# A change to a kernel

A Trainium2 kernel in Tile. Each change is traced through the code before it is run; then its result is given, and at the end why.

## The kernel

This version passes the check below. Parts that the changes do not touch are left out, as marked.

~~~python
import struct
from contextlib import ExitStack
import concourse.bass as bass
import concourse.tile as tile
from concourse import mybir
from concourse.bass import ds
from concourse.masks import make_identity
from concourse._compat import with_exitstack
F32 = mybir.dt.float32
BF16 = mybir.dt.bfloat16
I32 = mybir.dt.int32
U16 = mybir.dt.uint16
# ... lines 13 to 15 left out
PSUM = bass.MemoryType.PSUM
# ... lines 17 to 20 left out
P = 128
# ... lines 22 to 25 left out
def common_path(
# ... lines 27 to 39 left out
    bd: bass.AP,
    out: bass.AP,
    odd: bass.AP,
):
    nc = tc.nc
    N, C = x.shape
# ... lines 46 to 49 left out
    HID = W1.shape[1]
    NX = Wg.shape[1]
    KC = C // P
    KH = HID // P
    EPS = 1e-5
    SLOPE = 0.2
    NB = -(-N // P)
# ... lines 57 to 60 left out
    ND, NC, WIN = 14, 4, 40
    NR = WIN - ND
    NS = NC * P
    T = ND + NC
# ... lines 65 to 76 stand in the diff
    dram = ctx.enter_context(tc.tile_pool(name="scratch", bufs=1, space=DRAM))
    dram4 = ctx.enter_context(tc.tile_pool(name="scratch4", bufs=4, space=DRAM))
    table = dram.tile([N, TW], F32, name="table")
    keys = dram.tile([NWIN, WIN], I32, name="keys")
    by_expert = dram.tile([SPARE + P, RW], F32, name="by_expert")
    ident = const.tile([P, P], F32, name="ident")
    make_identity(nc, ident)
    iota_s = const.tile([P, NS], F32, name="iota_s")
# ... lines 85 to 87 left out
    iota_p = const.tile([P, 1], F32, name="iota_p")
    nc.gpsimd.iota(iota_p, pattern=[[0, 1]], base=0, channel_multiplier=1,
                   allow_small_or_imprecise_dtypes=True)
    slot_of = const.tile([P, NC], F32, name="slot_of")
    nc.gpsimd.iota(slot_of, pattern=[[P, NC]], base=0, channel_multiplier=1,
                   allow_small_or_imprecise_dtypes=True)
    before = const.tile([P, P], F32, name="before")
    nc.vector.tensor_scalar(before, iota_r, iota_p, None, op0=ALU.is_gt)
    ones = const.tile([P, P], F32, name="ones")
    nc.vector.memset(ones, 1.0)
# ... lines 98 to 103 stand in the diff
    blank = const.tile([P, RW], F32, name="blank")
    nc.gpsimd.memset(blank, 0.0)
    nc.gpsimd.memset(blank[:, RW - 1:], float(N))
    first_f = const.tile([P, NB + 1], F32, name="first_f")
    nc.gpsimd.iota(first_f[:, 0:1], pattern=[[0, 1]], base=0, channel_multiplier=KS,
                   allow_small_or_imprecise_dtypes=True)
    first = const.tile([P, NB + 1], I32, name="first")
    nc.gpsimd.iota(first[:, 0:1], pattern=[[0, 1]], base=0, channel_multiplier=KS)
    cnt = const.tile([P, NB], F32, name="cnt")
    late = const.tile([P, NB, 2], F32, name="late")
    bad = const.tile([P, 3], F32, name="bad")
    src_term = const.tile([P, NB, 2 * H, 3], BF16, name="src_term")
    def rows_of(b):
        return min(P, N - b * P)
    def rsqrt(pool, o, var, name):
        n = list(var.shape)
        ve = pool.tile(n, F32, name=name + "ve")
        nc.vector.tensor_scalar(ve, var, EPS, None, op0=ALU.add)
        gi = pool.tile(n, I32, name=name + "gi")
        nc.vector.tensor_single_scalar(gi, ve.bitcast(I32), 1, op=ALU.logical_shift_right)
        nc.vector.tensor_scalar(gi, gi, -1.0, float(0x5F375A00), op0=ALU.mult, op1=ALU.add)
        g = gi.bitcast(F32)
        sq = pool.tile(n, F32, name=name + "sq")
        for it in range(3):
            nc.vector.tensor_mul(sq, g, g)
            nc.vector.scalar_tensor_tensor(sq, sq, -0.5, ve, op0=ALU.mult, op1=ALU.mult)
            nc.vector.scalar_tensor_tensor(o if it == 2 else g, sq, 1.5, g, op0=ALU.add, op1=ALU.mult)
    def thirds(o, v, pool, name):
        piece = pool.tile([3, v.shape[-1]], BF16, name=name, bufs=1)
        for i in range(3):
# ... lines 134 to 136 left out
            else:
                nc.vector.scalar_tensor_tensor(o, piece, ident[:3, i:i + 1], o, op0=ALU.mult, op1=ALU.add)
            if i < 2:
                nc.vector.tensor_sub(v, v, piece)
    with ExitStack() as edges:
        edges.enter_context(tc.manual_schedule())
        plan = []
# ... lines 144 to 150 stand in the diff
        pfix = edges.enter_context(tc.tile_pool(name="pfix", bufs=1, space=PSUM))
        ps2 = edges.enter_context(tc.tile_pool(name="eps2", bufs=2, space=PSUM))
        pff = edges.enter_context(tc.tile_pool(name="pff", bufs=3, space=PSUM))
        fix = pfix.tile([P, 512], F32, name="fix")
# ... lines 155 to 157 left out
        sp = pre.enter_context(tc.tile_pool(name="sort", bufs=1))
        wp = pre.enter_context(tc.tile_pool(name="projw", bufs=3))
        gpool = pre.enter_context(tc.tile_pool(name="projg", bufs=3))
# ... lines 161 to 163 left out
        def load_edges(name, v, fill):
            t = sp.tile([P, ES], I32, name=name)
# ... lines 166 to 170 left out
        if E > E0 * P:
            with nc.allow_non_contiguous_dma(reason="under 128 edges"):
# ... lines 173 to 175 left out
        w_sb = sp.tile([P, KC, TW], F32, name="w_sb")
        nc.scalar.dma_start(out=w_sb[:, :, :HC], in_=W.rearrange("(k p) c -> p k c", p=P))
        a_bc = sp.tile([P, 2 * D], F32, name="a_bc")
        nc.scalar.dma_start(out=a_bc, in_=a.partition_broadcast(P))
        bias = sp.tile([P, TW], F32, name="bias")
        nc.scalar.dma_start(out=bias[:, :HC], in_=Wb.partition_broadcast(P))
# ... lines 182 to 185 left out
        filler = sp.tile([P, KS - ES], I32, name="filler")
# ... lines 187 to 192 left out
        def exchange(v, o, d, flip):
# ... lines 194 to 209 left out
            elif r:
# ... lines 211 to 225 left out
        bufs = [key0.bitcast(F32)] + [keyb if i % 2 == 0 else keya for i in range(len(steps))]
# ... lines 227 to 229 left out
        def keep_keys():
            nc.sync.dma_start(out=by_row[:, :ES], in_=bufs[-1].bitcast(I32))
        bias3 = sp.tile([3, TW], BF16, name="bias3")
        sq = sp.tile([P, KC, H], F32, name="sq")
        top = sp.tile([P, H], F32, name="top")
        junk2 = sp.tile([P, D], F32, name="junk2")
        def columns(k):
            v = bias if k == KC else w_sb[:, k, :]
# ... lines 238 to 303 left out
        def n_xn(b):
            xn = node["xn", b] = wp.tile([P, C], F32, name="xn", bufs=4)
            nc.scalar.activation(xn, chunk("xg", b), AF.Identity, bias=nm[:, b:b + 1], scale=rs[:, b:b + 1])
        def n_turn(b):
            pT = node["pT", b] = ps2.tile([P, 512], F32, name="pm")
            xn = node.pop(("xn", b))
            for k in range(KC):
                nc.tensor.transpose(pT[:, k * P:(k + 1) * P], xn[:, k * P:(k + 1) * P], ident)
        def n_turned(b):
            xT = node["xT", b] = wp.tile([P, KC * P], F32, name="xT")
            nc.scalar.copy(xT, node.pop(("pT", b))[:, :KC * P])
        def n_project(b):
            pW = node["pW", b] = pff.tile([P, 512], F32, name="pf")
            xT = node.pop(("xT", b))
            nc.tensor.matmul(pW[:, :TW], ones_bf[:3, :], bias3, start=True, stop=False)
            for k in range(KC):
                nc.tensor.matmul(pW[:, :TW], xT[:, k * P:(k + 1) * P], w_sb[:, k, :],
                                 start=False, stop=(k == KC - 1))
        def n_row(b):
            if b % CH == 0:
                node["tb", b] = gpool.tile([P, CH, TW], F32, name="tb")
            nc.scalar.copy(chunk("tb", b), node.pop(("pW", b))[:, :TW])
        def n_store(b0):
            n = min(NB, b0 + CH) - b0
            tb = node["tb", b0][:, :n]
            nc.scalar.copy(z_all[:, b0:b0 + n, :], tb[:, :, HC + H:])
# ... lines 330 to 348 left out
        for k in range(KC):
            early(0.1, columns, k)
        early(0.2, bound)
        early(0.3, columns, KC)
# ... lines 353 to 356 left out
        for i, (d, flip) in enumerate(steps):
# ... lines 358 to 367 left out
        for j, b in enumerate(range(n4, NB - 1)):
# ... lines 369 to 394 left out
        def weights():
            pre.close()
            wts = edges.enter_context(tc.tile_pool(name="wts", bufs=1))
            wt["w1"] = wts.tile([P, KC, HID], F32, name="w1_sb")
            nc.sync.dma_start(out=wt["w1"], in_=W1.rearrange("(k p) f -> p k f", p=P))
            wt["b1"] = wts.tile([P, KH], F32, name="b1_sb")
            wt["wg"] = wts.tile([P, KH, G], F32, name="wg_sb")
            nc.vector.memset(wt["wg"], 0.0)
            with nc.allow_non_contiguous_dma(reason="small loads"):
                nc.sync.dma_start(out=wt["b1"], in_=b1.rearrange("(j p) -> p j", p=P))
                nc.sync.dma_start(out=wt["wg"][:, :, :NX], in_=Wg.rearrange("(j p) e -> p j e", p=P))
            wt["bg"] = wts.tile([P, NX], F32, name="bg_bc")
            nc.sync.dma_start(out=wt["bg"], in_=bg.partition_broadcast(P))
            wt["wd"] = wts.tile([P, NX * KH * C], F32, name="wd_sb")
            wt["fold"] = wts.tile([P, NX], F32, name="fold")
            nc.vector.memset(wt["fold"], 0.0)
            for g in range(4):
                nc.vector.tensor_add(wt["fold"], wt["fold"], ident[:, g * G:g * G + NX])
        def expert_weights(e):
# ... lines 414 to 422 stand in the diff
        at(3, 81, lambda: thirds(bd3, wt["v"], fw, "bd_p"))
        for e in range(NX):
            at(3 + e, 80, expert_weights, e)
        win, kept, rows, own, sums, res = {}, {}, {}, {}, {}, {}
        def window(b):
            win[b] = kp.tile([P, WIN], I32, name="win")
# ... lines 429 to 432 left out
        def measure(b):
            w = win[b].bitcast(F32)
            mine = kp.tile([P, WIN], F32, name="mine")
            mark = int(0x40000000 + ((b + 1) << 20))
            nc.vector.tensor_scalar(mine, w, of_bits(mark), None, op0=ALU.is_lt, op1=ALU.add,
# ... lines 438 to 452 stand in the diff
            nc.vector.tensor_copy(late[:, b, :], p_o)
            base = late[:, b, 0:1]
            stop = kp.tile([P, 1], F32, name="stop")
            nc.vector.tensor_add(stop, base, over)
            rest_i = kp.tile([P, NR], I32, name="rest_i")
            nc.vector.tensor_single_scalar(rest_i, w[:, ND:], 0xFFFFF, op=ALU.bitwise_and)
            rest = kp.tile([P, NR + 1], F32, name="rest")
            nc.vector.tensor_scalar(rest[:, :NR], rest_i, 8192.0, None, op0=ALU.add)
            nc.vector.tensor_copy(rest[:, NR:], base)
            pick = kp.tile([P, NS], F32, name="pick")
            nc.vector.tensor_scalar(pick, iota_s, base, None, op0=ALU.is_ge)
            nc.vector.scalar_tensor_tensor(pick, iota_s, stop, pick, op0=ALU.is_lt, op1=ALU.mult)
            top_i = kp.tile([P, ND], I32, name="top_i")
            nc.vector.tensor_single_scalar(top_i, w[:, :ND], 13, op=ALU.logical_shift_right)
            loc = kp.tile([P, T], F32, name="loc", bufs=5)
            nc.vector.tensor_scalar(loc[:, :ND], top_i, float(0x20000 + b * P), None, op0=ALU.subtract)
            kept[b].update(loc=loc, rest=rest, pick=pick)
        def judge():
            nc.vector.tensor_scalar(cnt, cnt, float(WIN - 1), None, op0=ALU.is_gt, op1=ALU.max,
                                    accum_out=bad[:, 0:1])
            nc.vector.tensor_scalar(cnt, late[:, :, 1], float(NS), None, op0=ALU.is_gt, op1=ALU.max,
                                    accum_out=bad[:, 1:2])
            p_bad = fix[:1, 488:491]
# ... lines 476 to 481 stand in the diff
            k["pm"] = ps2.tile([P, 512], F32, name="pm")
            pk = k["pm"][:, :NC * (NR + 1)].rearrange("p (c r) -> p c r", c=NC)
            for c in range(NC):
                nc.tensor.matmul(pk[:, c, :], k["pick"][:, c * P:(c + 1) * P], k["rest"], start=True, stop=True)
        def choose(b):
            k = kept[b]
            loc, dsti = k["loc"], k["dsti"]
            pk = k["pm"][:, :NC * (NR + 1)].rearrange("p (c r) -> p c r", c=NC)
            col = kp.tile([P, NC], F32, name="col")
            nc.vector.tensor_sub(col, slot_of, pk[:, :, NR])
            hit = kp.tile([P, NC, NR], F32, name="hit")
# ... lines 493 to 495 left out
            got = kp.tile([P, NC], F32, name="got")
            nc.vector.tensor_reduce(got, hit, AX.X, ALU.add)
            got_i = kp.tile([P, NC], I32, name="got_i")
# ... lines 499 to 501 left out
            nc.vector.tensor_scalar(loc[:, ND:], got_i, -1.0, None, op0=ALU.add)
        def spread(b):
            k = kept[b]
            pl = k.pop("pm")[:T, 512 - P:]
            nc.tensor.transpose(pl, k["loc"], ident)
            lT = kp.tile([T, P], BF16, name="lT")
            nc.scalar.copy(lT, pl)
            lrow = dram4.tile([T, P], BF16, name="lrow")
            nc.sync.dma_start(out=lrow, in_=lT)
            k["lbc"] = kp.tile([P, T * P], BF16, name="lbc")
            nc.sync.dma_start(out=k["lbc"], in_=lrow.rearrange("t p -> (t p)").partition_broadcast(P))
        def compare(b):
            lbc = kept[b]["lbc"]
            nc.vector.tensor_scalar(lbc, lbc, iota_p, None, op0=ALU.is_equal)
        def factors(b):
            k = kept[b]
            k["ps"] = ps2.tile([P, 512], F32, name="pm")
            p_s = k["ps"][:, :T * 2 * H * 3].rearrange("p (t c) -> p t c", t=T)
            lbc = k.pop("lbc")
# ... lines 521 to 523 left out
        def factor_sums(b):
            k = kept[b]
            k["fs"] = ep.tile([P, T, 2 * H], F32, name="fs")
            p_s = k.pop("ps")[:, :T * 2 * H * 3].rearrange("p (t a i) -> p t a i", t=T, i=3)
            nc.vector.tensor_reduce(k["fs"], p_s, AX.X, ALU.add)
        def fetch(b, q):
            wg = gp.tile([P, HT, TW], F32, name="wg")
            seen["latest"] = "wg"
            for t in range(HT):
                nc.gpsimd.indirect_dma_start(
                    out=wg[:, t, :], out_offset=None, in_=table[:, :],
                    in_offset=bass.IndirectOffsetOnAxis(ap=kept[b]["dsti"][:, q * HT + t:q * HT + t + 1], axis=0))
            rows[b, q] = [wg]
# ... lines 537 to 541 left out
        def compare_back(b, q):
            hot = ep.tile([P, HT, P], F32, name="hot", bufs=3)
            nc.vector.tensor_tensor(hot, iota_ps.unsqueeze(1).to_broadcast([P, HT, P]),
                                    kept[b]["loc"][:, q * HT:(q + 1) * HT].unsqueeze(2).to_broadcast([P, HT, P]),
                                    op=ALU.is_equal)
            rows[b, q].append(hot)
        def weigh(b, q):
            wg = rows[b, q][0]
# ... lines 550 to 553 left out
            nc.vector.tensor_mul(fe, kept[b]["fs"][:, ts, :], wg[:, :, HC:])
            nc.vector.tensor_max(p_w, fe[:, :, :H], fe[:, :, H:])
            nc.scalar.copy(wg[:, :, HC:HC + H], p_w)
            wgv = wg[:, :, :HC].rearrange("p t (h d) -> p t h d", d=D)
            nc.vector.tensor_mul(wgv, wgv, p_w.unsqueeze(3).to_broadcast([P, HT, H, D]))
        def add_up(b, q):
            wg, hot = rows.pop((b, q))
            if q == 0:
                sums[b] = ps2.tile([P, HC + H], F32, name="p_a")
            for t in range(HT):
                nc.tensor.matmul(sums[b], hot[:, t, :], wg[:, t, :HC + H],
                                 start=(q == 0 and t == 0), stop=(q * HT + t == T - 1))
# ... lines 566 to 576 stand in the diff
            xo, wo = own[b][:r, 0, :], own.pop(b)[:r, 1, :]
            p_a = sums.pop(b)
            lone = ep.tile([P, 1], F32, name="lone")
            nc.vector.tensor_scalar(lone[:r], p_a[:r, HC:HC + 1], 0.0, None, op0=ALU.is_equal)
            den = ep.tile([P, H], F32, name="den")
            nc.vector.tensor_scalar(den[:r], p_a[:r, HC:], lone[:r], None, op0=ALU.add)
            nc.vector.reciprocal(den[:r], den[:r])
            nc.vector.scalar_tensor_tensor(xo, wo, lone[:r], xo, op0=ALU.mult, op1=ALU.add)
            for h in range(H):
                hs = slice(h * D, (h + 1) * D)
                nc.vector.scalar_tensor_tensor(o[:, hs], p_a[:r, hs], den[:r, h:h + 1], xo[:, hs],
                                               op0=ALU.mult, op1=ALU.add)
# ... lines 589 to 591 left out
        order = fc.tile([P, NX], F32, name="order")
        nc.gpsimd.iota(order, pattern=[[-1, NX]], base=NX, channel_multiplier=0,
                       allow_small_or_imprecise_dtypes=True)
        heads = fc.tile([P, NX], F32, name="heads")
        nc.gpsimd.iota(heads, pattern=[[CAP, NX]], base=0, channel_multiplier=0,
                       allow_small_or_imprecise_dtypes=True)
        count = fc.tile([P, NX], F32, name="count")
        nc.vector.tensor_copy(count, heads)
        done = fc.tile([1, NX], F32, name="done")
# ... lines 601 to 606 stand in the diff
            tc.add_to_no_dep_group(group, ins)
            seen[group] = 1
        def apart(group):
# ... lines 610 to 617 stand in the diff
            pT = pff.tile([P, 512], F32, name="pf")
            for k in range(KC):
                for i, xn in enumerate(xns):
# ... lines 621 to 631 stand in the diff
                for k in range(KC):
                    nc.tensor.matmul(ph[:, :w], wt["w1"][:, k, j * P:(j + 1) * P], xT[:, k, :w],
# ... lines 634 to 640 stand in the diff
            rr, mom = res[k]["rows"], res[k].pop("mom")
            rsqrt(fw, rr[:, :nb, C + 1], mom[:, :nb, 1], "n2")
            nc.vector.scalar_tensor_tensor(rr[:, :nb, C], mom[:, :nb, 0], -1.0, rr[:, :nb, C + 1],
                                           op0=ALU.mult, op1=ALU.mult)
            nc.vector.tensor_copy(rr[:, :nb, C + 3], token[:, bs[0]:bs[0] + nb])
# ... lines 646 to 687 stand in the diff
            lg = res[k]["lg"][:, :nb]
            mx = res[k]["mx"] = fw.tile([P, FB], F32, name="mx")
            nc.vector.tensor_reduce(mx[:, :nb], lg, AX.X, ALU.max)
            nc.vector.tensor_sub(lg, lg, mx[:, :nb].unsqueeze(2).to_broadcast([P, nb, NX]))
        def g_exp(k):
            lg = res[k]["lg"][:, :len(blocks_of(k))]
            nc.scalar.activation(lg, lg, AF.Exp)
        def g_choose(k):
            bs = blocks_of(k)
            nb = len(bs)
            lg, mx = res[k].pop("lg")[:, :nb], res[k].pop("mx")[:, :nb]
            mxb = mx.unsqueeze(2).to_broadcast([P, nb, NX])
            sx = fw.tile([P, FB], F32, name="sx")[:, :nb]
            nc.vector.tensor_reduce(sx, lg, AX.X, ALU.add)
            nc.vector.reciprocal(sx, sx)
            nc.vector.tensor_mul(lg, lg, sx.unsqueeze(2).to_broadcast([P, nb, NX]))
            nc.vector.tensor_reduce(mx, lg, AX.X, ALU.max)
            nc.vector.tensor_copy(res[k]["rows"][:, :nb, C + 2], mx)
            ordb = order.unsqueeze(1).to_broadcast([P, nb, NX])
            nc.vector.tensor_tensor(lg, lg, mxb, op=ALU.is_equal)
            nc.vector.tensor_mul(lg, lg, ordb)
            nc.vector.tensor_reduce(mx, lg, AX.X, ALU.max)
            oh = res[k]["oh"] = fw.tile([P, FB, NX], F32, name="oh")
            r = rows_of(bs[-1])
# ... lines 712 to 716 left out
        def g_count(k):
            nb = len(blocks_of(k))
            ohf = res[k]["oh"][:, :nb].rearrange("p b e -> p (b e)")
            pr = res[k]["pr"] = pff.tile([P, 512], F32, name="pf")
            nc.tensor.matmul(pr[:, :nb * NX], before, ohf, start=True, stop=True)
            nc.tensor.matmul(pr[:, 64:64 + nb * NX], ones, ohf, start=True, stop=True)
        def g_place(k):
            nb = len(blocks_of(k))
            oh, pr = res[k].pop("oh"), res[k].pop("pr")
            p_bef = pr[:, :nb * NX].rearrange("p (b e) -> p b e", e=NX)
            p_tot = pr[:, 64:64 + nb * NX].rearrange("p (b e) -> p b e", e=NX)
            at = fw.tile([P, FB + 1, NX], F32, name="at")
# ... lines 729 to 734 left out
            place = fw.tile([P, FB], F32, name="place")
            nc.vector.tensor_reduce(place[:, :nb], at[:, :nb], AX.X, ALU.add)
            place_i = res[k]["place"] = fw.tile([P, FB], I32, name="place_i")
            nc.vector.tensor_copy(place_i[:, :nb], place[:, :nb])
        def g_send(k):
            place_i, rr = res[k].pop("place"), res[k].pop("rows")
            for i, b in enumerate(blocks_of(k)):
                r = rows_of(b)
                apart("rows")
# ... lines 744 to 746 left out
                distinct(st.ins, "rows")
        def pad_lists():
            end_i = fw.tile([1, NX], I32, name="end_i")
            nc.vector.tensor_copy(end_i, count[:1])
            for e in range(NX):
                _, eo = nc.values_load_multi_w_load_instructions(
                    end_i[:, e:e + 1], engines=[SP], min_val=0, max_val=SPARE - P,
                    skip_runtime_bounds_check_because="a list holds N rows at most")
                st = nc.sync.dma_start(out=by_expert[ds(eo[0], P), :], in_=blank)
                distinct(st.ins, "rows")
        def tabulate(k, n, last):
            if last:
                pad_lists()
            full_i = fw.tile([1, NX], I32, name="full_i")
            nc.vector.tensor_scalar(full_i, count[:1], float(P - 1 if last else 0), None, op0=ALU.add)
            nc.vector.tensor_single_scalar(full_i, full_i, 7, op=ALU.logical_shift_right)
            upto = fw.tile([1, NX + 1], F32, name="upto")
            nc.vector.memset(upto[:, :1], 0.0)
            avail = fw.tile([1, NX], F32, name="avail")
# ... lines 766 to 771 stand in the diff
            nc.vector.tensor_add(done, shift, upto[:, 1:])
            past = fw.tile([1, NMAX, NX + 1], F32, name="past")[:, :n]
            nc.vector.tensor_tensor(past, upto.unsqueeze(1).to_broadcast([1, n, NX + 1]),
                                    iota_s[:1, :n].unsqueeze(2).to_broadcast([1, n, NX + 1]), op=ALU.is_le)
            tab_f = fw.tile([1, 2, NMAX], F32, name="tab_f")[:, :, :n]
            nc.vector.tensor_reduce(tab_f[:, 0, :], past[:, :, 1:], AX.X, ALU.add)
            pickd = fw.tile([1, NMAX, NX], F32, name="pickd")[:, :n]
            nc.vector.tensor_sub(pickd, past[:, :, :NX], past[:, :, 1:])
# ... lines 780 to 786 stand in the diff
                nc.vector.tensor_add(tab_f[:, 1, :], tab_f[:, 1, :], spare)
                nc.vector.tensor_scalar(tab_f[:, 0, :], tab_f[:, 0, :], float(NX - 1), None, op0=ALU.min)
            who = res[k]["who"] = fw.tile([1, NMAX, 2], I32, name="who")
            nc.vector.tensor_scalar(who[:, :n, 0], tab_f[:, 0, :], float(KH * C), None, op0=ALU.mult)
            nc.vector.tensor_scalar(who[:, :n, 1], tab_f[:, 0, :], float(C), None, op0=ALU.mult)
            where = res[k]["where"] = fw.tile([1, NMAX], I32, name="where")
            nc.vector.tensor_scalar(where[:, :n], tab_f[:, 1, :], float(P), None, op0=ALU.mult)
        def w_load(k, t0, nt):
# ... lines 795 to 817 stand in the diff
                who[0:1, t0 + i, 0:1], engines=[PE], min_val=0, max_val=(NX - 1) * KH * C,
                skip_runtime_bounds_check_because=reason)
            _, bo = nc.values_load_multi_w_load_instructions(
                who[0:1, t0 + i, 1:2], engines=[PE], min_val=0, max_val=(NX - 1) * C,
                skip_runtime_bounds_check_because=reason)
            py = res[k]["py", t0, i] = pff.tile([P, 512], F32, name="pf")
            nc.tensor.matmul(py[:, :C], ones_bf[:3, :], bd3[:, ds(bo[0], C)], start=True, stop=False)
            for j in range(KH):
                nc.tensor.matmul(py[:, :C], hT[:, j, i * P:(i + 1) * P],
                                 wt["wd"][:, ds(wo[0] + j * C, C)], start=False, stop=(j == KH - 1))
# ... lines 828 to 835 stand in the diff
        def w_send(k, t0, i):
            apart("out")
            st = nc.gpsimd.indirect_dma_start(
                out=out[:, :], out_offset=bass.IndirectOffsetOnAxis(ap=res[k]["idx", t0][:, i:i + 1], axis=0),
                in_=res[k].pop(("y", t0, i)), in_offset=None, bounds_check=N - 1, oob_is_err=False)
            distinct(st.ins, "out")
        for b in range(NB):
# ... lines 843 to 853 left out
            at(u + 3, 62, owned, b)
            for q in range(3):
                at(u + q, 30, fetch, b, q)
                at(u + q + 1, 48, compare_back, b, q)
# ... lines 858 to 915 stand in the diff
def gat_then_ffn_kernel(
    ctx: ExitStack,
    tc: tile.TileContext,
    x: bass.AP,
# ... lines 920 to 929 left out
    bd: bass.AP,
    out: bass.AP,
):
    keep = ctx.enter_context(tc.tile_pool(name="keep", bufs=1))
    odd = keep.tile([1, 1], I32, name="odd")
    common_path(tc, x, src, dst, W, Wb, a, W1, b1, Wg, bg, Wd, bd, out, odd)
    flag = tc.nc.values_load(odd[0:1, 0:1], min_val=0, max_val=1,
                             skip_runtime_bounds_check_because="a flag, 0 or 1")
    with tc.If(flag > 0):
        general_path(tc, x, src, dst, W, Wb, a, W1, b1, Wg, bg, Wd, bd, out)
@with_exitstack
def general_path(
# ... lines 942 to 954 left out
    bd: bass.AP,
    out: bass.AP,
):
    nc = tc.nc
    N, C = x.shape
# ... lines 960 to 963 left out
    HID = W1.shape[1]
    NX = Wg.shape[1]
    KC = C // P
    KH = HID // P
    EPS = 1e-5
    SLOPE = 0.2
    NB = -(-N // P)
    NBP = NB + 1
    EC = -(-E // P)
    G = 4
# ... lines 974 to 980 left out
    const = ctx.enter_context(tc.tile_pool(name="g_const", bufs=1))
    dram = ctx.enter_context(tc.tile_pool(name="g_scratch", bufs=1, space=DRAM))
    table = dram.tile([N, TW], F32, name="table")
    slots = dram.tile([P * NT, 2], I32, name="slots")
    ident = const.tile([P, P], F32, name="ident")
    make_identity(nc, ident)
    iota_r = const.tile([P, P], F32, name="iota_r")
    nc.gpsimd.iota(iota_r, pattern=[[1, P]], base=0, channel_multiplier=0,
                   allow_small_or_imprecise_dtypes=True)
    iota_p = const.tile([P, 1], F32, name="iota_p")
    nc.gpsimd.iota(iota_p, pattern=[[0, 1]], base=0, channel_multiplier=1,
                   allow_small_or_imprecise_dtypes=True)
    eps_t = const.tile([P, 1], F32, name="eps_t")
    nc.vector.memset(eps_t, EPS)
    nbig = const.tile([P, 1], F32, name="nbig")
    nc.vector.memset(nbig, -BIG)
    acc = const.tile([P, NBP * AW], F32, name="acc")
    accv = acc.rearrange("p (b h d) -> p b h d", h=H, d=DA)
    state = const.tile([P, NBP * SW], F32, name="state")
    statev = state.rearrange("p (b s) -> p b s", s=SW)
    norm2 = const.tile([P, NB, 2], F32, name="norm2")
    loc = const.tile([P, NT], F32, name="loc")
    rec = const.tile([P, NT, 2], I32, name="rec")
    tile_blk = const.tile([1, NT], I32, name="tile_blk")
# ... lines 1005 to 1018 left out
    with ExitStack() as sort:
        sp = sort.enter_context(tc.tile_pool(name="g_sort", bufs=1))
# ... lines 1021 to 1044 left out
        before = sp.tile([P, P], F32, name="before")
        nc.vector.tensor_scalar(before, iota_r, iota_p, None, op0=ALU.is_gt)
        upto = sp.tile([P, P], F32, name="upto")
        nc.vector.tensor_scalar(upto, iota_r, iota_p, None, op0=ALU.is_ge)
        ones = sp.tile([P, P], F32, name="ones")
# ... lines 1050 to 1069 left out
        nc.tensor.matmul(p_all, ones, row, start=True, stop=True)
        p_pre = sps.tile([P, NBP], F32, name="p_pre")
        nc.tensor.matmul(p_pre, before, row, start=True, stop=True)
        nt_all = tiles_of(p_all, P, "nt_all")
        last = sp.tile([P, NBP], F32, name="last")
        nc.vector.tensor_tensor_scan(last, nt_all, nt_all, 0.0, op0=ALU.add, op1=ALU.max)
# ... lines 1076 to 1093 left out
        for t0 in range(0, NT, 512):
# ... lines 1095 to 1126 left out
        wp = sort.enter_context(tc.tile_pool(name="g_projw", bufs=3))
        pps = sort.enter_context(tc.tile_pool(name="g_projps", bufs=2, space=PSUM))
# ... lines 1129 to 1134 left out
        for b in range(NB):
# ... lines 1136 to 1139 left out
            xn = wp.tile([P, C], F32, name="xn")
            nc.vector.tensor_scalar(xn[:r], xt[:r], mv[:r, 0:1], rs[:r], op0=ALU.subtract, op1=ALU.mult)
            pT = pps.tile([P, KC, P], F32, name="pT")
            for k in range(KC):
                nc.tensor.transpose(pT[:, k, :r], xn[:r, k * P:(k + 1) * P], ident[:r, :r])
            xT = wp.tile([P, KC, P], F32, name="xT")
# ... lines 1146 to 1166 left out
    wts = ctx.enter_context(tc.tile_pool(name="g_wts", bufs=1))
# ... lines 1168 to 1181 left out
    with ExitStack() as edges:
        gp = edges.enter_context(tc.tile_pool(name="g_gath", bufs=3))
# ... lines 1184 to 1188 left out
        def scores(t0):
# ... lines 1190 to 1209 left out
            _, blk_of = nc.values_load_multi_w_load_instructions(
# ... lines 1211 to 1259 left out
        for t0 in range(G, NT + G, G):
# ... lines 1261 to 1287 left out
    with ExitStack() as ffn:
        fc = ffn.enter_context(tc.tile_pool(name="g_ffnc", bufs=1))
        fw = ffn.enter_context(tc.tile_pool(name="g_ffnw", bufs=2))
        fo = ffn.enter_context(tc.tile_pool(name="g_ffno", bufs=3))
        q1 = ffn.enter_context(tc.tile_pool(name="g_fps1", bufs=1, space=PSUM))
# ... lines 1293 to 1296 left out
        for b0 in range(0, NB, 4):
            bs = range(b0, min(NB, b0 + 4))
            rows = [rows_of(b) for b in bs]
            ntok = sum(rows)
            xT = fw.tile([P, KC, 4 * P], F32, name="xT2")
            xns = []
            for b, r in zip(bs, rows):
                xn = fo.tile([P, C], F32, name="xn2", bufs=6)
# ... lines 1305 to 1309 left out
            for k in range(KC):
                pT = q1.tile([P, 4 * P], F32, name="pT2")
# ... lines 1312 to 1314 left out
            hT = fw.tile([P, KH, 4 * P], F32, name="hT")
# ... lines 1316 to 1322 left out
            pl = q1.tile([P, 4, NX], F32, name="pl")
            lg = fw.tile([P, 4, NX], F32, name="lg")
# ... lines 1325 to 1362 left out
                    py = q2.tile([P, 2, C], F32, name="py")
# ... lines 1364 to 1393 left out
~~~

## The check

Each version is built for the chip and then run in the instruction-level simulator with its race detector on. The run must end, and the outputs must be finite and agree with the reference within bounds. A version can fail by a data race, a semaphore race, a deadlock, NaN or inf, wrong values, a read of memory that it has not written, or a refusal by the build. The simulator fills memory that was never written with NaN and refuses most reads of bytes that still belong to an earlier tile. Tile gives a tile its slot at its first write; tiles of one tag take their slots in the order in which the code first writes them, while other ready work may be reordered; a deadlock over slots is found when the kernel is built.

## Change 1, to the kernel above

~~~diff
--- before.py
+++ after.py
@@ -65,12 +65,14 @@
     HT = T // 3
     TW = HC + 2 * H
     FB = 4
-    NPH = -(-NB // FB)
+    NPH = -(-(NB - 1) // FB) + 1
     G = P // 4
     RW = C + 4
     CAP = (-(-N // P) + 1) * P
     SPARE = NX * CAP
     NMAX = 2 * NX
+    TILES = (N + NX * (P - 1)) // P - 1
+    LAG = NX * P // 2
     SPREAD = 60.0
     NWIN = -(-P * KS // WIN)
     const = ctx.enter_context(tc.tile_pool(name="const", bufs=1))
@@ -98,6 +100,8 @@
     token = const.tile([P, NB], F32, name="token")
     nc.gpsimd.iota(token, pattern=[[P, NB]], base=0, channel_multiplier=1,
                    allow_small_or_imprecise_dtypes=True)
+    before_bf = const.tile([P, P], BF16, name="before_bf")
+    nc.vector.tensor_copy(before_bf, before)
     ones_bf = const.tile([P, P], BF16, name="ones_bf")
     nc.gpsimd.memset(ones_bf, 1.0)
     bd3 = const.tile([3, NX * C], BF16, name="bd3")
@@ -144,7 +148,7 @@
         def at(slot, place, fn, *args):
             plan.append((slot, place, len(plan), fn, args))
         kp = edges.enter_context(tc.tile_pool(name="keyp", bufs=2))
-        gp = edges.enter_context(tc.tile_pool(name="gath", bufs=6))
+        gp = edges.enter_context(tc.tile_pool(name="gath", bufs=5))
         ep = edges.enter_context(tc.tile_pool(name="edge", bufs=2))
         fc = edges.enter_context(tc.tile_pool(name="ffnc", bufs=1))
         fw = edges.enter_context(tc.tile_pool(name="ffnw", bufs=2))
@@ -414,9 +418,8 @@
             wdv = wt["wd"].rearrange("p (e j c) -> p e j c", e=NX, c=C)
             nc.sync.dma_start(out=wdv[:, e], in_=Wd[e].rearrange("(j p) c -> p j c", p=P))
         def expert_bias():
-            v = fw.tile([P, KH, 2 * P], F32, name="hT").rearrange("p j t -> p (j t)")[:3, :NX * C]
-            nc.sync.dma_start(out=v, in_=bd.rearrange("e c -> (e c)").partition_broadcast(3))
-            wt["v"] = v
+            wt["v"] = hT.rearrange("p j t -> p (j t)")[:3, :NX * C]
+            nc.sync.dma_start(out=wt["v"], in_=bd.rearrange("e c -> (e c)").partition_broadcast(3))
         wt = {}
         at(1, 80, weights)
         at(1, 81, expert_bias)
@@ -438,15 +441,15 @@
                                     accum_out=cnt[:, b:b + 1])
             nc.vector.tensor_add(first_f[:, b + 1:b + 2], first_f[:, b:b + 1], cnt[:, b:b + 1])
             nc.vector.tensor_copy(first[:, b + 1:b + 2], first_f[:, b + 1:b + 2])
-            over = kp.tile([P, 1], F32, name="over")
+            over = kp.tile([P, 1], BF16, name="over")
             nc.vector.tensor_scalar(over, cnt[:, b:b + 1], float(-ND), 0.0, op0=ALU.add, op1=ALU.max)
             dsti = kp.tile([P, T], I32, name="dsti", bufs=5)
             nc.vector.tensor_single_scalar(dsti[:, :ND], win[b][:, :ND], 0x1FFF, op=ALU.bitwise_and)
             kept[b] = {"over": over, "dsti": dsti}
         def prefix(b):
             p_o = kept[b]["po"] = fix[:, 480 + 2 * (b % 4):482 + 2 * (b % 4)]
-            nc.tensor.matmul(p_o[:, 0:1], before, kept[b]["over"], start=True, stop=True)
-            nc.tensor.matmul(p_o[:, 1:2], ones, kept[b]["over"], start=True, stop=True)
+            nc.tensor.matmul(p_o[:, 0:1], before_bf, kept[b]["over"], start=True, stop=True)
+            nc.tensor.matmul(p_o[:, 1:2], ones_bf, kept[b]["over"], start=True, stop=True)
         def split(b):
             w = win.pop(b)
             over, p_o = kept[b]["over"], kept[b]["po"]
@@ -476,6 +479,7 @@
             nc.tensor.matmul(p_bad, ones[:, :1], bad, start=True, stop=True)
             odd_f = fc.tile([1, 1], F32, name="odd_f")
             nc.vector.tensor_reduce(odd_f, p_bad, AX.X, ALU.max)
+            nc.vector.tensor_tensor(odd_f, odd_f, over, op=ALU.max)
             nc.vector.tensor_scalar(odd, odd_f, 0.0, None, op0=ALU.is_gt)
         def gather_late(b):
             k = kept[b]
@@ -566,11 +570,12 @@
         def finish(b):
             kept.pop(b)
             r = rows_of(b)
-            k, i = b // FB, b % FB
+            k = -(-b // FB)
+            i = b - blocks_of(k)[0]
             if i == 0:
                 res[k] = {"rows": fw.tile([P, FB, RW], F32, name="res"),
                           "mom": fw.tile([P, FB, 2], F32, name="mom")}
-                if N < (k + 1) * FB * P:
+                if blocks_of(k)[-1] == NB - 1 and N % P:
                     nc.vector.memset(res[k]["rows"], 0.0)
                     nc.vector.memset(res[k]["mom"], 0.0)
             o = res[k]["rows"][:r, i, :]
@@ -601,6 +606,7 @@
         nc.vector.tensor_scalar(done, heads[:1], 1.0 / P, None, op0=ALU.mult)
         seen = {}
         idle = fc.tile([1, 1], F32, name="idle")
+        over = fc.tile([1, 1], F32, name="over")
         def distinct(ins, group):
             if group in seen:
                 tc.declare_no_dep(ins, group=group, reason="places are distinct")
@@ -610,8 +616,9 @@
             if seen.get("latest") == group:
                 nc.gpsimd.memset(idle, 0.0)
             seen["latest"] = group
-        def normed(v, name):
-            xn = fw.tile([P, C], F32, name=name)
+        hT = fc.tile([P, KH, FB * P], F32, name="hT")
+        def normed(v):
+            xn = fw.tile([P, C], F32, name="xnf", bufs=4)
             nc.scalar.activation(xn, v[:, :C], AF.Identity, bias=v[:, C:C + 1], scale=v[:, C + 1:C + 2])
             return xn
         def turn(xns):
@@ -621,11 +628,10 @@
                     nc.tensor.transpose(pT[:, (k * len(xns) + i) * P:(k * len(xns) + i + 1) * P],
                                         xn[:, k * P:(k + 1) * P], ident)
             return pT
-        def turned(pT, n):
-            xT = fw.tile([P, KC, 2 * P], F32, name="xT")
-            nc.scalar.copy(xT[:, :, :n * P], pT[:, :KC * n * P].rearrange("p (k t) -> p k t", k=KC))
-            return xT
-        def hidden(xT, hT, n, js):
+        def turned(xT, pT, i, n):
+            nc.scalar.copy(xT[:, :, 2 * i * P:(2 * i + n) * P],
+                           pT[:, :KC * n * P].rearrange("p (k t) -> p k t", k=KC))
+        def hidden(xT, n, js):
             w = n * P
             for j in js:
                 ph = pff.tile([P, 512], F32, name="pf")
@@ -634,7 +640,7 @@
                                      start=(k == 0), stop=(k == KC - 1))
                 nc.scalar.activation(hT[:, j, :w], ph[:, :w], AF.Gelu, bias=wt["b1"][:, j:j + 1])
         def blocks_of(k):
-            return range(k * FB, min(NB, (k + 1) * FB))
+            return range(max(0, (k - 1) * FB + 1), min(NB, k * FB + 1))
         def g_norm(k):
             bs = blocks_of(k)
             nb = len(bs)
@@ -646,42 +652,36 @@
         def pair_of(k, i):
             return range(2 * i, min(2 * i + 2, len(blocks_of(k))))
         def g_xn(k, i):
-            res[k]["xn", i] = [normed(res[k]["rows"][:, j, :], "xng") for j in pair_of(k, i)]
+            res[k]["xn", i] = [normed(res[k]["rows"][:, j, :]) for j in pair_of(k, i)]
         def g_turn(k, i):
             res[k]["pT", i] = turn(res[k].pop(("xn", i)))
         def g_turned(k, i):
-            res[k]["xT", i] = turned(res[k].pop(("pT", i)), len(pair_of(k, i)))
-        def g_hidden(k, i, part):
-            if part == 0:
-                res[k]["hT", i] = fw.tile([P, KH, 2 * P], F32, name="hT")
-            xT = res[k]["xT", i] if part == 0 else res[k].pop(("xT", i))
-            hidden(xT, res[k]["hT", i], len(pair_of(k, i)), range(part * KH // 2, (part + 1) * KH // 2))
-        def g_logits(k, i):
-            w = len(pair_of(k, i)) * P
-            hT = res[k].pop(("hT", i))
-            plg = pff.tile([P, 512], F32, name="pf")
+            if i == 0:
+                res[k]["xT"] = fw.tile([P, KC, FB * P], F32, name="xT")
+            turned(res[k]["xT"], res[k].pop(("pT", i)), i, len(pair_of(k, i)))
+        def g_hidden(k, part):
+            hidden(res[k]["xT"], len(blocks_of(k)), range(part * KH // 4, (part + 1) * KH // 4))
+        def g_logits(k):
+            w = len(blocks_of(k)) * P
+            plg = res[k]["plg"] = pff.tile([P, 512], F32, name="pf")
             for j in range(KH):
                 g = j % 4
                 nc.tensor.matmul(plg[g * G:(g + 1) * G, :w], wt["wg"][:, j, :], hT[:, j, :w],
                                  start=(j < 4), stop=(j >= KH - 4), tile_position=(0, g * G))
-            res[k]["plg", i] = plg
-        def g_logits_out(k, i):
-            w = len(pair_of(k, i)) * P
-            lgT = fw.tile([P, 2 * P], F32, name="lgT")
-            nc.scalar.copy(lgT[:, :w], res[k].pop(("plg", i))[:, :w])
-            res[k]["lgT", i] = lgT
-        def g_fold(k, i):
-            lgT = res[k].pop(("lgT", i))
-            pl = pff.tile([P, 512], F32, name="pf")
-            for n, _ in enumerate(pair_of(k, i)):
+        def g_logits_out(k):
+            w = len(blocks_of(k)) * P
+            lgT = res[k]["lgT"] = fw.tile([P, FB * P], F32, name="lgT", bufs=1)
+            nc.scalar.copy(lgT[:, :w], res[k].pop("plg")[:, :w])
+        def g_fold(k):
+            lgT = res[k].pop("lgT")
+            pl = res[k]["pl"] = pff.tile([P, 512], F32, name="pf")
+            for n, _ in enumerate(blocks_of(k)):
                 nc.tensor.matmul(pl[:, n * NX:(n + 1) * NX], lgT[:, n * P:(n + 1) * P], wt["fold"], start=True, stop=True)
-            res[k]["pl", i] = pl
-        def g_bias(k, i):
-            n = len(pair_of(k, i))
-            if i == 0:
-                res[k]["lg"] = fw.tile([P, FB, NX], F32, name="lg")
-            nc.vector.tensor_add(res[k]["lg"][:, 2 * i:2 * i + n],
-                                 res[k].pop(("pl", i))[:, :n * NX].rearrange("p (b e) -> p b e", e=NX),
+        def g_bias(k):
+            n = len(blocks_of(k))
+            res[k]["lg"] = fw.tile([P, FB, NX], F32, name="lg")
+            nc.vector.tensor_add(res[k]["lg"][:, :n],
+                                 res[k].pop("pl")[:, :n * NX].rearrange("p (b e) -> p b e", e=NX),
                                  wt["bg"].unsqueeze(1).to_broadcast([P, n, NX]))
         def g_max(k):
             nb = len(blocks_of(k))
@@ -766,6 +766,8 @@
             nc.vector.tensor_copy(avail, full_i)
             nc.vector.tensor_sub(avail, avail, done)
             nc.vector.tensor_tensor_scan(upto[:, 1:], avail, avail, 0.0, op0=ALU.add, op1=ALU.max)
+            if last:
+                nc.vector.tensor_scalar(over, upto[:, NX:], float(-n), None, op0=ALU.add)
             nc.vector.tensor_scalar(upto[:, 1:], upto[:, 1:], float(n), None, op0=ALU.min)
             shift = fw.tile([1, NX], F32, name="shift")
             nc.vector.tensor_sub(shift, done, upto[:, :NX])
@@ -780,7 +782,7 @@
             nc.vector.tensor_mul(pickd, pickd, shift.unsqueeze(1).to_broadcast([1, n, NX]))
             nc.vector.tensor_reduce(tab_f[:, 1, :], pickd, AX.X, ALU.add)
             nc.vector.tensor_add(tab_f[:, 1, :], tab_f[:, 1, :], iota_s[:1, :n])
-            if last:
+            if n:
                 spare = fw.tile([1, NMAX], F32, name="spare")[:, :n]
                 nc.vector.tensor_scalar(spare, tab_f[:, 1, :], -1.0, float(SPARE // P), op0=ALU.mult, op1=ALU.add)
                 nc.vector.tensor_mul(spare, spare, past[:, :, NX])
@@ -795,23 +797,22 @@
             _, ro = nc.values_load_multi_w_load_instructions(
                 res[k]["where"][0:1, t0:t0 + nt], engines=[SP], min_val=0, max_val=SPARE,
                 skip_runtime_bounds_check_because="a tile of a list, or the spare tile")
-            sr = res[k]["sr", t0] = fw.tile([P, 2, RW], F32, name="sr", bufs=4)
+            sr = res[k]["sr", t0] = fw.tile([P, FB, RW], F32, name="sr")
+            res[k]["nt", t0] = nt
             for i in range(nt):
                 nc.sync.dma_start(out=sr[:, i, :], in_=by_expert[ds(ro[i], P), :])
-        def w_xn(k, t0, nt):
+        def w_xn(k, t0, i, nt):
             sr = res[k]["sr", t0]
-            res[k]["wxn", t0] = [normed(sr[:, i, :], "xnr") for i in range(nt)]
-        def w_turn(k, t0, nt):
-            res[k]["wpT", t0] = turn(res[k].pop(("wxn", t0)))
-        def w_turned(k, t0, nt):
-            res[k]["wxT", t0] = turned(res[k].pop(("wpT", t0)), nt)
+            res[k]["wxn", t0, i] = [normed(sr[:, j, :]) for j in range(2 * i, min(nt, 2 * i + 2))]
+        def w_turn(k, t0, i, nt):
+            res[k]["wpT", t0, i] = turn(res[k].pop(("wxn", t0, i)))
+        def w_turned(k, t0, i, nt):
+            if i == 0:
+                res[k]["wxT", t0] = fw.tile([P, KC, FB * P], F32, name="xT")
+            turned(res[k]["wxT", t0], res[k].pop(("wpT", t0, i)), i, min(2, nt - 2 * i))
         def w_hidden(k, t0, nt, part):
-            if part == 0:
-                res[k]["whT", t0] = fw.tile([P, KH, 2 * P], F32, name="hT")
-            xT = res[k]["wxT", t0] if part == 0 else res[k].pop(("wxT", t0))
-            hidden(xT, res[k]["whT", t0], nt, range(part * KH // 2, (part + 1) * KH // 2))
+            hidden(res[k]["wxT", t0], nt, range(part * KH // 4, (part + 1) * KH // 4))
         def w_expert(k, t0, i):
-            hT = res[k]["whT", t0]
             who = res[k]["who"]
             reason = "an expert's number, at most NX - 1"
             _, wo = nc.values_load_multi_w_load_instructions(
@@ -828,8 +829,9 @@
         def w_out(k, t0, i):
             sr = res[k]["sr", t0]
             if i == 0:
-                idx = res[k]["idx", t0] = fw.tile([P, 2], I32, name="idx", bufs=4)
-                nc.vector.tensor_copy(idx, sr[:, :, C + 3])
+                idx = res[k]["idx", t0] = fw.tile([P, FB], I32, name="idx")
+                nt = res[k]["nt", t0]
+                nc.vector.tensor_copy(idx[:, :nt], sr[:, :nt, C + 3])
             y = res[k]["y", t0, i] = fw.tile([P, C], F32, name="y", bufs=3)
             nc.vector.scalar_tensor_tensor(y, res[k].pop(("py", t0, i))[:, :C], sr[:, i, C + 2:C + 3], sr[:, i, :C],
                                            op0=ALU.mult, op1=ALU.add)
@@ -858,58 +860,51 @@
                 at(u + q + 1, 50, weigh, b, q)
                 at(u + q + 2, 32, add_up, b, q)
             at(u + 5, 14, finish, b)
-        at(3 * NB + 1, 90, judge)
         worked = 0
+        u = [3 * blocks_of(k)[-1] + 5 for k in range(NPH)]
         for k in range(NPH):
             bs = blocks_of(k)
-            u = 3 * bs[-1] + 5
+            v = u[k]
             last = k == NPH - 1
-            at(u, 34, g_norm, k)
+            at(v, 34, g_norm, k)
             for i in range(-(-len(bs) // 2)):
-                at(u + 2 * i, 52, g_xn, k, i)
-                at(u + 2 * i + 1, 38, g_turn, k, i)
-                at(u + 2 * i + 1, 54, g_turned, k, i)
-                at(u + 2 * i + 2, 20, g_hidden, k, i, 0)
-                at(u + 2 * i + 3, 20, g_hidden, k, i, 1)
-                at(u + 2 * i + 4, 36, g_logits, k, i)
-                at(u + 2 * i + 4, 56, g_logits_out, k, i)
-                at(u + 2 * i + 5, 36, g_fold, k, i)
-                at(u + 2 * i + 6, 12, g_bias, k, i)
-            v = u + 2 * -(-len(bs) // 2) + 4
-            at(v, 35, g_max, k)
-            at(v, 58, g_exp, k)
-            at(v + 1, 35, g_choose, k)
-            at(v + 2, 36, g_count, k)
-            at(v + 3, 35, g_place, k)
-            at(v + 4, 44, g_send, k)
-            rows_in = min(N, (k + 1) * FB * P)
-            goal = (N + NX * (P - 1)) // P if last else max(0, (rows_in - NX * (P - 1)) // P)
-            n = goal - worked
-            worked = goal
+                at(v + 0.5 * i, 52, g_xn, k, i)
+                at(v + 1 + 0.5 * i, 38, g_turn, k, i)
+                at(v + 1 + 0.5 * i, 54, g_turned, k, i)
+            for q in range(4):
+                at(v + 2 + q, 20, g_hidden, k, q)
+            at(v + 6, 19, g_logits, k)
+            at(v + 6, 56, g_logits_out, k)
+            at(v + 7, 36, g_fold, k)
+            at(v + 8, 12, g_bias, k)
+            at(v + 8, 35, g_max, k)
+            at(v + 8, 58, g_exp, k)
+            at(v + 9, 35, g_choose, k)
+            at(v + 10, 36, g_count, k)
+            at(v + 11, 35, g_place, k)
+            at(v + 12, 44, g_send, k)
+            rows_in = min(N, (bs[-1] + 1) * P)
+            n = (TILES if last else max(0, (rows_in - LAG) // P)) - worked
+            worked += n
             if n == 0:
                 continue
-            at(v + 4, 35, tabulate, k, n, last)
-            if k < NPH - 3:
-                s0, gap, lead = v + 8, 4, 3
-            elif k < NPH - 2:
-                s0, gap, lead = v + 10, 2, 3
-            elif not last:
-                s0, gap, lead = v + 5, 2, 1
-            else:
-                s0, gap, lead = max(v + 5, s0 + gap), 2, 1
-            for i in range(-(-n // 2)):
-                t0, nt = 2 * i, min(2, n - 2 * i)
-                at(s0 - lead, 64, w_load, k, t0, nt)
-                at(s0, 52, w_xn, k, t0, nt)
-                at(s0 + 1, 38, w_turn, k, t0, nt)
-                at(s0 + 1, 54, w_turned, k, t0, nt)
-                at(s0 + 2, 20, w_hidden, k, t0, nt, 0)
-                at(s0 + 3, 20, w_hidden, k, t0, nt, 1)
+            at(v + 12, 35 if not last else 46, tabulate, k, n, last)
+            s0 = v + 14 if last else u[k + 1] + 4
+            for t0 in range(0, n, FB):
+                nt = min(FB, n - t0)
+                at(s0 - (3 if not last else 1), 64, w_load, k, t0, nt)
+                for i in range(-(-nt // 2)):
+                    at(s0 + 0.5 * i, 52, w_xn, k, t0, i, nt)
+                    at(s0 + 1 + 0.5 * i, 38, w_turn, k, t0, i, nt)
+                    at(s0 + 1 + 0.5 * i, 54, w_turned, k, t0, i, nt)
+                for q in range(4):
+                    at(s0 + 2 + q, 20, w_hidden, k, t0, nt, q)
                 for j in range(nt):
-                    at(s0 + 4 + j, 22, w_expert, k, t0, j)
-                    at(s0 + 5 + j, 11, w_out, k, t0, j)
-                    at(s0 + 5 + j, 45, w_send, k, t0, j)
-                s0 += gap
+                    at(s0 + 6 + j, 22, w_expert, k, t0, j)
+                    at(s0 + 7 + j, 11, w_out, k, t0, j)
+                    at(s0 + 7 + j, 45, w_send, k, t0, j)
+                s0 += 4 + nt
+        at(v + 12, 47, judge)
         for _, _, _, fn, args in sorted(plan):
             fn(*args)
 @with_exitstack
~~~

### Trace

**Step 1. Hunks in order.**
- Constants: `NPH`, `TILES`, `LAG`.
- Const pool: `before_bf`, [P, P] BF16.
- `gath` bufs 6 to 5.
- `expert_bias` stages in the shared `hT` instead of an fw tile.
- `over` in `measure` becomes BF16; `prefix` uses `before_bf` and `ones_bf`.
- `judge` maxes in a second `over`, [1, 1] in fc.
- `finish`: new phase numbering and memset condition.
- `hT` becomes one fc tile [P, KH, 512]; tag "xnf" bufs 4; `xT` is 512 wide.
- `blocks_of`: phase 0 has one block, the others four.
- g_ chain: one pass per phase; `lgT` bufs 1.
- `tabulate`: writes `over`; the spare redirect is now always on.
- w_ chain: four tiles at a time; `sr` and `idx` have FB columns, bufs 2.
- The plan: new slots; `judge` at `v + 12`, place 47.

**Step 2. Phase indexing.** `k = -(-b // FB)` gives b=0 to 0, b=1..4 to 1, b=5..8 to 2. `blocks_of(0)` is [0], `blocks_of(1)` is 1..4, `blocks_of(2)` is 5..8. `i = b - blocks_of(k)[0]` runs 0..3. `NPH = ceil((NB-1)/4) + 1` covers the last block. The memset covers a partial last block; shorter phases are read through `:nb`. Consistent.

**Step 3. BF16 prefix.** `over` is max(cnt-14, 0). In blocks that pass the flag cnt is at most 39, so it is an integer up to 25, exact in BF16. `before_bf` holds 0 and 1, copied after `before` is written. Both matmul operands are BF16 and the output is fp32 PSUM. `tensor_add(stop, base, over)` mixes F32 with BF16; VectorE computes in FP32 after converting integers and narrower inputs, as the Trainium skill's VectorE page says. Larger counts raise the flag through `cnt > WIN - 1`. Exact.

**Step 4. Two names `over`.** `measure` and `split` assign their own local. `judge` and `tabulate` only read the outer name, the fc tile. It is written in `tabulate` under `if last`, before the clamp to n, from `upto[:, NX:]`, shape [1, 1]. That runs at place 46 and `judge` at 47 of the same slot. Written before read, provided the last n is not 0: TILES exceeds earlier `worked`, so it is positive.

**Step 5. Is `hT` overwritten while needed?** With v=u[k]: g_hidden writes at v+2..v+5, place 20; g_logits reads at v+6, place 19. The w_ chain of phase k-1 has s0 = v+4, so w_hidden writes at v+6..v+9, place 20, after the logits. w_expert reads at v+10..v+13. The next g_hidden is at v+14 when phases are 12 slots apart. In the last phase s0=v+14: writes v+16..19, experts v+20..23, next tiles from s0=v+22 write at v+24. For short nt, `s0 += 4 + nt` puts the next write at s0+6+nt against a last read at s0+5+nt. The early use by `expert_bias` (slot 1) and `thirds` (slot 3) precedes g_hidden(0) at slot 7. Emission order is right; Tile's tracking adds the waits.

**Step 6. Does w_load follow tabulate?** tabulate(k) is at u[k]+12; w_load at s0-3 = u[k+1]+1. For a four-block next phase u[k+1]=u[k]+12, so u[k]+13: after. With nb blocks in the last phase, u[k+1]=u[k]+3·nb; nb=3 gives u[k]+10, and `res[k]["where"]` would be missing when the build traces it. So the plan needs nb=4, that is NB = 4m+1. N is not printed. The removed plan gives a hint: its `max(v + 5, s0 + gap)` matters only if the last phase came soon after the one before. With a full old last phase, v'+5 = v+17, well past s0+gap of about v+11; with one block in it, v'+5 = v+6, where the max is needed. One remaining block means NB = 4m+1, which fits, and two would also fit. This stays open but leans to safe.

**Step 7. Slots.**
- `res`: phase k is released at g_send, u[k]+12; phase k+2's first finish is at u[k]+15. Two suffice.
- "xnf": g_xn takes four at v and v+0.5, turned at v+1 and v+1.5.
- `xT`: g uses v+1..v+5, w uses v+5..v+9. Two.
- `sr`: from v+1 to w_out at v+14; the next at v+13. In the last phase loads fall at v+13, v+21, v+29 and v+37, with reads ending v+24 for the first. Two.
- `who`: u[k]+12 to u[k]+25, next at u[k]+24. Two.
- `wg`: one per slot, used up two slots later; five suffice for the printed users.

**Step 8. PSUM "pf", bufs 3.** `plg` lives from place 19 to 56 of v+6 while w_hidden takes KH/4 tiles, each freed by its own Gelu; two slots remain to rotate. `pr` lives from v+10, place 36, to v+11, place 35; beside it py0 is freed at v+11, place 11, before py1 at place 22. No more than three. Each matmul output is at most 512 fp32, one bank, the Trainium skill's PSUM limit. `plg`'s four column groups sit on separate quadrants, each with its own start flag, so no group clears another.

**Step 9. Space.** The pT layout gives KC·2·128 ≤ 512, so C ≤ 256. `hT`, `lgT`, `sr` and the normed tiles keep their totals; `xT` grows by KC·2 KiB, `before_bf` by 256 B, and one `gath` buffer is freed. Growth is small.

**Step 10. Fewer full tiles than n.** `LAG = NX*P//2` no longer guarantees n full tiles. Entries past the available ones have `past[:, :, NX]` = 1 and, through `if n:`, go to SPARE//P with expert NX-1. `done` advances only by the clamped `upto`, so no real tile is skipped. A backlog beyond the last n makes `over` positive, `odd` 1, and `general_path` recomputes. Spare rows should carry index N, outside `bounds_check=N - 1`. The store that fills the spare rows is in left-out lines; the printed `pad_lists` never writes them. n stays within NMAX: with NX=8 and nb=4 it is about 14 of 16.

**Step 11. Row stores and loads.** `distinct` frees only stores of group "rows" from each other. `pad_lists` at 46 follows g_send at 44, and w_load in the last phase is at v+13. Loads still depend on the stores. `where` is [1, NMAX], and slices of up to four registers lie inside it.

**Step 12. Weighing.** Buffer lifetimes, the shared `hT`, the new operands and the overflow fallback all follow through. The riskiest new access is the shared `hT`, closed by `at(v + 6, 19, g_logits, k)` ahead of place 20. What could still break it is a block count not of the form 4m+1, a build failure, and the unseen fill of the spare tile. The forecast is a pass.

Verdict before the run: it passes the check (chance of passing: 71 in 100).

### Result

The version passed the check. It also gave the right result on a Trainium2 chip.

## Why change 1 passed

A near version read memory that it had not written, or went out of bounds:

~~~text
RuntimeError: Attempt to read data for sbuf tensor sr_3609 (id: 642) accessed memory that's partially uninitialized
~~~

From that version to this one:

~~~diff
--- before.py
+++ after.py
@@ -799,4 +799,5 @@
                 skip_runtime_bounds_check_because="a tile of a list, or the spare tile")
             sr = res[k]["sr", t0] = fw.tile([P, FB, RW], F32, name="sr")
+            res[k]["nt", t0] = nt
             for i in range(nt):
                 nc.sync.dma_start(out=sr[:, i, :], in_=by_expert[ds(ro[i], P), :])
@@ -830,5 +831,6 @@
             if i == 0:
                 idx = res[k]["idx", t0] = fw.tile([P, FB], I32, name="idx")
-                nc.vector.tensor_copy(idx, sr[:, :, C + 3])
+                nt = res[k]["nt", t0]
+                nc.vector.tensor_copy(idx[:, :nt], sr[:, :nt, C + 3])
             y = res[k]["y", t0, i] = fw.tile([P, C], F32, name="y", bufs=3)
             nc.vector.scalar_tensor_tensor(y, res[k].pop(("py", t0, i))[:, :C], sr[:, i, C + 2:C + 3], sr[:, i, :C],
~~~

The easiest place to break was the widened row tile. `sr` is now `[P, FB, RW]`, but `w_load` fills it only with `for i in range(nt):`, and the plan sets `nt = min(FB, n - t0)`. A group shorter than FB leaves the tail columns unwritten.

This version records `res[k]["nt", t0] = nt` and copies `idx[:, :nt]` from `sr[:, :nt, C + 3]`, so each column read has been loaded. `w_xn` stops at `min(nt, 2 * i + 2)`, and the plan calls `w_out` and `w_send` only for `range(nt)`.

The near version copied `sr[:, :, C + 3]`, all FB columns. Its message names `sr_3609` as "partially uninitialized". The two versions differ only in this copy and the stored `nt`, so the failing read is the whole-width copy in a short group. The message does not say which group.

The rule is the checker's, stated with the check: a version can fail by a read of memory that it has not written. The surplus indices would not have been used, since `w_send` takes one column `i` below `nt`. Harm on a chip is therefore unlikely (near version on a chip: not run).

The trace in hindsight. The forecast was right, but no step decided this risk. Step 1 noted "`sr` and `idx` have FB columns", and step 7 checked only slot lifetimes; nothing compared the `nt` columns loaded with the columns copied into `idx`. Step 12's riskiest access, the shared `hT`, was a real one and its order holds, but it is not where the near version failed.



Step 6 rested on a guess from the removed plan about the size of the last phase, and step 10 on a left-out fill of the spare rows. The pass settles both for the inputs checked, along with space and slot deadlock.

To carry over. When a tile is widened to hold a larger group while its loading loop still runs to a variable count, check that every read of the whole tile is cut to that same count for a short group.
